# A change to a kernel

A Trainium2 kernel in Tile. Each change is traced through the code before it is run; then its result is given, and at the end why.

## The inputs

From the reference program:

~~~python
kernel_name = 'mk_conv_attn_hybrid_d2_conv_nhwc96_b0d37e'
~~~

The reference program's inputs, by name, type and shape:

~~~text
x: float32 [4, 64, 64, 96]
L0_conv_ln_gamma: float32 [96]
L0_conv_ln_beta: float32 [96]
L0_conv_W_in: float32 [96, 4896]
L0_conv_b_in: float32 [4896]
L0_conv_W_out: float32 [96, 96]
L0_conv_b_out: float32 [96]
L1_attn_Wqkv: float32 [96, 288]
L1_attn_bqkv: float32 [288]
L1_attn_Wff: float32 [96, 96]
L1_attn_bff: float32 [96]
L1_ffn_W1: float32 [384, 96]
L1_ffn_b1: float32 [384]
L1_ffn_W2: float32 [96, 384]
L1_ffn_b2: float32 [96]
~~~

## The kernel

This version passes the check below. Lines that stand in the diff are not repeated here, as marked.

~~~python
from contextlib import ExitStack
import concourse.bass as bass
import concourse.tile as tile
from concourse import mybir
from concourse.masks import make_identity
from concourse._compat import with_exitstack
F32 = mybir.dt.float32
F32R = mybir.dt.float32r
F16 = mybir.dt.float16
F8 = mybir.dt.float8e5
AF = mybir.ActivationFunctionType
ALU = mybir.AluOpType
AX = mybir.AxisListType
P = 128
B, H, W, C = 4, 64, 64, 96
L = H * W
S = 16
CA = C + 1
# ... lines 19 to 26 stand in the diff
D = C // HEADS
# ... lines 28 to 33 stand in the diff
    tc: tile.TileContext,
    x: bass.AP,
    ln_gamma: bass.AP,
    ln_beta: bass.AP,
    w_in: bass.AP,
    b_in: bass.AP,
    w_out: bass.AP,
    b_out: bass.AP,
    wqkv: bass.AP,
    bqkv: bass.AP,
    wff: bass.AP,
    bff: bass.AP,
    w1: bass.AP,
    b1: bass.AP,
    w2: bass.AP,
    b2: bass.AP,
    out: bass.AP,
):
    nc = tc.nc
    PSUM = bass.MemoryType.PSUM
# ... lines 54 to 72 stand in the diff
        load_x(0, i)
    ident = const.tile([P, P], F32, name="ident")
    make_identity(nc, ident)
    ones = const.tile([P, P], F32, name="ones")
    nc.gpsimd.memset(ones, 1.0)
    mhalf = const.tile([P, G], F32, name="mhalf")
    nc.gpsimd.memset(mhalf, -0.5)
    fold = const.tile([P, 32], F32, name="fold")
# ... lines 81 to 90 stand in the diff
        out=hmask, in_=hmask, compare_op=ALU.is_ge, fill=0.0, base=0,
        pattern=[[-D, HEADS], [0, D]], channel_multiplier=1,
    )
    nc.gpsimd.affine_select(
        out=hmask, in_=hmask, compare_op=ALU.is_ge, fill=0.0, base=D - 1,
        pattern=[[D, HEADS], [0, D]], channel_multiplier=-1,
    )
    gam = const.tile([C, 1], F32, name="gam")
    nc.scalar.dma_start(gam, ln_gamma.unsqueeze(1))
    bet = const.tile([C, 1], F32, name="bet")
    nc.scalar.dma_start(bet, ln_beta.unsqueeze(1))
    prologue = ExitStack()
    stage = prologue.enter_context(tc.tile_pool(name="stage", bufs=1))
    def split_weights(dst, src, lo_engine):
        nc.scalar.copy(dst[0:C, 0], src)
        lo_engine.tensor_tensor(dst[0:C, 1], src, dst[0:C, 0].bitcast(F32), ALU.subtract)
        v = dst.bitcast(F32)
        nc.sync.dma_start(v[C:P, 0], v[64:C, 0])
# ... lines 109 to 114 stand in the diff
        nc.scalar.dma_start(b_dug[:, k : k + 1], b_in[k * C : (k + 1) * C].unsqueeze(1))
# ... lines 116 to 123 stand in the diff
        row = stage.tile([1, C * S], F32, tag="row", name=f"row_{c0}")
        nc.scalar.dma_start(row, b_in[c0 : c0 + C * S].unsqueeze(0))
        rowp = stage.tile([1, NCG, S, 32], F32, tag="rowp", name=f"rowp_{c0}")
        nc.gpsimd.tensor_copy(rowp, row.rearrange("k (g c s) -> k g s c", g=NCG, s=S))
        per_cg = []
        for cg in range(NCG):
            t = const.tile([P, 3, NSH * P], F32R, tag=f"w{k}{cg}", name=f"w{k}{cg}")
            src = raw[:, cg * 32 * S : (cg + 1) * 32 * S].rearrange("k (c s) -> k s c", s=S)
            split_weights(
                t.rearrange("k n (s c) -> k n s c", s=S), src, nc.vector if cg % 2 else nc.gpsimd
            )
# ... lines 135 to 146 stand in the diff
    nc.scalar.dma_start(w_o[C:CA, :], b_out.unsqueeze(0))
    w_qkv = const.tile([CA, 3 * C], F32, name="w_qkv")
    nc.scalar.dma_start(w_qkv[0:C, :], wqkv)
    nc.scalar.dma_start(w_qkv[C:CA, :], bqkv.unsqueeze(0))
    w_ff = const.tile([C, C], F32, name="w_ff")
    nc.scalar.dma_start(w_ff, wff)
# ... lines 153 to 159 stand in the diff
    nc.scalar.dma_start(kvff[C:CA, :], bff.unsqueeze(0))
    w1_q = const.tile([C, HID], F8, name="w1_q")
    w2_q = const.tile([P, NK, C], F8, name="w2_q")
    b1_q = const.tile([P, NK], F32, name="b1_q")
    b2_q = const.tile([P, C], F32, name="b2_q")
    w1_sb = stage.tile([P, NK, C], F32, name="w1_sb")
# ... lines 166 to 173 stand in the diff
    nc.vector.tensor_copy(w1_q, w1_ps, saturate=False)
# ... lines 175 to 181 stand in the diff
    nc.vector.tensor_copy(b1_q, b1_8)
    b2_sb = stage.tile([P, C], F32, name="b2_sb")
    nc.scalar.dma_start(b2_sb, b2.partition_broadcast(P))
    b2_8 = stage.tile([P, C], F8, name="b2_8")
    nc.vector.tensor_copy(b2_8, b2_sb, saturate=False)
# ... lines 187 to 471 stand in the diff
    "L1_ffn_b1", "L1_ffn_W2", "L1_ffn_b2",
]
_OUTS = [((B, H, W, C), "float32")]
def kernel(**inputs):
    import numpy as _np
    import concourse.bacc as _bacc
    import concourse.tile as _tile
    from concourse import mybir as _mybir
    from concourse.bass_utils import run_bass_kernel_spmd as _run
    nc = _bacc.Bacc("TRN2", target_bir_lowering=False, num_devices=1)
    arrays, args = {}, []
    for name in _INS:
        a = _np.ascontiguousarray(inputs[name])
        arrays[f"in_{name}_dram"] = a
        args.append(nc.dram_tensor(f"in_{name}_dram", a.shape, _mybir.dt.from_np(a.dtype), kind="ExternalInput").ap())
    for i, (shape, dtype) in enumerate(_OUTS):
        dt = _mybir.dt.from_np(_np.dtype(dtype))
        args.append(nc.dram_tensor(f"out_{i}_dram", shape, dt, kind="ExternalOutput").ap())
    with _tile.TileContext(nc) as tc:
        conv_attn_hybrid_kernel(tc, *args)
    r = _run(nc, [arrays], core_ids=[0])
    got = tuple(r.results[0][f"out_{i}_dram"] for i in range(len(_OUTS)))
    return got[0]
~~~

## The check

Each version is built for the chip and then run in the instruction-level simulator with its race detector on. The run must end, and the outputs must be finite and agree with the reference within bounds. A version can fail by a data race, a semaphore race, a deadlock, NaN or inf, wrong values, a read of memory that it has not written, or a refusal by the build. The simulator fills memory that was never written with NaN and refuses most reads of bytes that still belong to an earlier tile. Tile gives a tile its slot at its first write; tiles of one tag take their slots in the order in which the code first writes them, while other ready work may be reordered; a deadlock over slots is found when the kernel is built.

## Change 1, to the kernel above

~~~diff
--- before.py
+++ after.py
@@ -19,8 +19,10 @@
 J = 4
 TC = P * J
 NCH = L // TC
+N = B * NCH
 NCG = C // 32
 NSH = S // 4
+NT = NCG * NSH
 G = 32
 GR = C // G
 HEADS = 6
@@ -28,6 +30,10 @@
 HID = 4 * C
 NK = HID // P
 A0, B0, C0 = 3 * C, 3 * C + C * S, 3 * C + 2 * C * S
+FRONT = -22
+GN0, GN_EVERY = 22, 6
+FFN0 = 15
+DRAIN_EVERY = 2
 @with_exitstack
 def conv_attn_hybrid_kernel(
     ctx: ExitStack,
@@ -54,19 +60,19 @@
     const = ctx.enter_context(tc.tile_pool(name="const", bufs=1))
     big = ctx.enter_context(tc.tile_pool(name="big", bufs=2))
     small = ctx.enter_context(tc.tile_pool(name="small", bufs=4))
-    pab = ctx.enter_context(tc.tile_pool(name="pab", bufs=3, space=PSUM))
-    pc = ctx.enter_context(tc.tile_pool(name="pc", bufs=2, space=PSUM))
-    pm = ctx.enter_context(tc.tile_pool(name="pm", bufs=2, space=PSUM))
-    pg = ctx.enter_context(tc.tile_pool(name="pg", bufs=1, space=PSUM))
+    psum = ctx.enter_context(tc.tile_pool(name="psum", bufs=1, space=PSUM))
+    BANKS = {"A": 2, "B": 1, "C": 1, "Y": 1, "M": 2, "G": 1}
+    def bank(tag, shape, name):
+        return psum.tile(shape, F32, tag=tag, name=name, bufs=BANKS[tag])
     x_v = x.rearrange("b h w c -> b (h w c)").rearrange(
-        "b (i p j c) -> b i p j c", i=NCH, p=P, j=J
+        "b (i j p c) -> b i p j c", i=NCH, p=P, j=J
     )
     out_v = out.rearrange("b h w c -> b (h w c)").rearrange(
-        "b (i p j c) -> b i p j c", i=NCH, p=P, j=J
+        "b (i j p c) -> b i p j c", i=NCH, p=P, j=J
     )
     xt = {}
     def load_x(b, i):
-        t = big.tile([P, J, C], F32, tag="x", name=f"x_{b}_{i}", bufs=2 * NCH + 2)
+        t = big.tile([P, J, C], F32, tag="x", name=f"x_{b}_{i}", bufs=2 * NCH + 5)
         nc.sync.dma_start(t, x_v[b, i])
         xt[b, i] = t
     for i in range(NCH):
@@ -81,10 +87,6 @@
     nc.gpsimd.tensor_tensor(fold, ident[:, 0:32], ident[:, 32:64], ALU.add)
     nc.gpsimd.tensor_tensor(fold, fold, ident[:, 64:96], ALU.add)
     nc.gpsimd.tensor_tensor(fold, fold, ident[:, 96:128], ALU.add)
-    sel = const.tile([P, NCG, C], F32, name="sel")
-    nc.gpsimd.memset(sel, 0.0)
-    for cg in range(NCG):
-        nc.gpsimd.tensor_copy(sel[:, cg, cg * 32 : (cg + 1) * 32], fold)
     hmask = const.tile([C, HEADS, D], F32, name="hmask")
     nc.gpsimd.memset(hmask, D ** -0.5)
     nc.gpsimd.affine_select(
@@ -109,6 +111,22 @@
         nc.sync.dma_start(v[C:P, 1], v[64:C, 1])
         nc.sync.dma_start(v[0:64, 2], v[0:64, 0])
         nc.sync.dma_start(v[64:P, 2], v[0:64, 1])
+    def split_rows(xs, xl, lo):
+        nc.sync.dma_start(xl[0:64, :].bitcast(F32), lo[0:64, :].bitcast(F32))
+        nc.sync.dma_start(xl[64:P, :].bitcast(F32), lo[0:64, :].bitcast(F32))
+        nc.sync.dma_start(xs[C:P, :].bitcast(F32), lo[64:C, :].bitcast(F32))
+    def project(ps, wt, split):
+        xs, xl = split
+        for n, mv in enumerate((xs, xs, xl)):
+            nc.tensor.matmul(ps, lhsT=wt[:, n], rhs=mv, start=(n == 0), stop=(n == 2))
+    bets = stage.tile([P, 2], F32R, name="bets")
+    betl = stage.tile([P, 2], F32R, name="betl")
+    betlo = stage.tile([C, 2], F32R, name="betlo")
+    nc.scalar.copy(bets[0:C, :], bet.to_broadcast([C, 2]))
+    nc.vector.tensor_tensor(
+        betlo, bet.to_broadcast([C, 2]), bets[0:C, :].bitcast(F32), ALU.subtract
+    )
+    split_rows(bets, betl, betlo)
     w_dug = const.tile([P, 3, 3 * C], F32R, name="w_dug")
     b_dug = const.tile([C, 3], F32, name="b_dug")
     for k in range(3):
@@ -116,8 +134,13 @@
     raw = stage.tile([C, A0], F32, name="raw0")
     nc.scalar.dma_start(raw, w_in[:, 0:A0])
     split_weights(w_dug, raw, nc.vector)
+    bias_ps = bank("M", [P, 3, NCG, NSH, 2], "bias_ps")
+    dug_ps = bank("Y", [C, 3, 2], "dug_ps")
+    for k in range(3):
+        project(dug_ps[:, k], w_dug[:, :, k * C : (k + 1) * C], (bets, betl))
+    nc.vector.tensor_tensor(b_dug, b_dug, dug_ps[:, :, 0], ALU.add)
     w_bac, b_bac = [], const.tile([P, 3, NCG, NSH], F32, name="b_bac")
-    bias_ps = pm.tile([P, 3, NCG, NSH], F32, tag="pm", name="bias_ps")
+    brow_ps = bank("C", [P, 3, NCG, NSH], "brow_ps")
     for k, c0 in enumerate((B0, A0, C0)):
         raw = stage.tile([C, C * S], F32, name=f"raw_{c0}")
         nc.scalar.dma_start(raw, w_in[:, c0 : c0 + C * S])
@@ -135,12 +158,14 @@
             per_cg.append(t)
             for sh in range(NSH):
                 nc.tensor.matmul(
-                    bias_ps[:, k, cg, sh : sh + 1],
+                    brow_ps[:, k, cg, sh : sh + 1],
                     lhsT=rowp[:, cg, sh * 4 : (sh + 1) * 4, :].rearrange("k s c -> k (s c)"),
                     rhs=ones[0:1, 0:1], start=True, stop=True,
                 )
+                project(bias_ps[:, k, cg, sh], t[:, :, sh * P : (sh + 1) * P], (bets, betl))
         w_bac.append(per_cg)
-    nc.vector.tensor_copy(b_bac, bias_ps)
+    nc.vector.tensor_copy(b_bac, brow_ps)
+    nc.vector.tensor_tensor(b_bac, b_bac, bias_ps[:, :, :, :, 0], ALU.add)
     w_b, w_a, w_c = w_bac
     w_o = const.tile([CA, C], F32, name="w_o")
     nc.scalar.dma_start(w_o[0:C, :], w_out)
@@ -153,7 +178,7 @@
     w_qt = const.tile([CA, CA], F32, name="w_qt")
     nc.gpsimd.memset(w_qt[C:CA, :], 0.0)
     nc.gpsimd.memset(w_qt[C:CA, C:CA], 1.0)
-    t_ps = pm.tile([C, CA], F32, tag="pm", name="wq_ps")
+    t_ps = bank("A", [C, CA], "wq_ps")
     nc.tensor.transpose(t_ps, w_qkv[:, 0:C], ident[:CA, :CA])
     nc.vector.tensor_copy(w_qt[0:C, :], t_ps)
     kvff = const.tile([CA, C], F32, name="kvff")
@@ -166,8 +191,8 @@
     nc.scalar.dma_start(w1_sb, w1.rearrange("(m p) k -> p m k", p=P))
     w2_sb = stage.tile([C, HID], F32, name="w2_sb")
     nc.scalar.dma_start(w2_sb, w2)
-    w1_ps = pm.tile([C, HID], F32, tag="pm", name="w1_ps")
-    w2_ps = pm.tile([P, NK, C], F32, tag="pm", name="w2_ps")
+    w1_ps = bank("A", [C, HID], "w1_ps")
+    w2_ps = bank("B", [P, NK, C], "w2_ps")
     for m in range(NK):
         nc.tensor.transpose(w1_ps[:, m * P : (m + 1) * P], w1_sb[:, m, :], ident)
         nc.tensor.transpose(w2_ps[:, m, :], w2_sb[:, m * P : (m + 1) * P], ident[:C, :C])
@@ -175,7 +200,7 @@
     nc.vector.tensor_copy(w2_q, w2_ps, saturate=False)
     b1_sb = stage.tile([NK, P], F32, name="b1_sb")
     nc.scalar.dma_start(b1_sb, b1.rearrange("(m p) -> m p", p=P))
-    b1_ps = pm.tile([P, NK], F32, tag="pm", name="b1_ps")
+    b1_ps = bank("A", [P, NK], "b1_ps")
     nc.tensor.transpose(b1_ps, b1_sb, ident[:NK, :NK])
     b1_8 = stage.tile([P, NK], F8, name="b1_8")
     nc.vector.tensor_copy(b1_8, b1_ps, saturate=False)
@@ -187,285 +212,472 @@
     nc.vector.tensor_copy(b2_q, b2_8)
     prologue.close()
     work = ctx.enter_context(tc.tile_pool(name="work", bufs=2))
-    yg_t, xa_t = [], []
+    yg = const.tile([CA, TC], F32, name="yg")
+    nc.gpsimd.memset(yg[C:CA, :], 1.0)
+    xa_t = []
     for r in range(2):
-        t = const.tile([CA, TC], F32, tag=f"yg{r}", name=f"yg{r}")
-        nc.gpsimd.memset(t[C:CA, :], 1.0)
-        yg_t.append(t)
         t = const.tile([P, J, CA], F32, tag=f"xa{r}", name=f"xa{r}")
         nc.gpsimd.memset(t[:, :, C:CA], 1.0)
         xa_t.append(t)
+    acc = bank("G", [P, 512], "acc")
+    gram_ps = acc[0:CA, 0:CA]
+    gs_ps = acc[0:1, 128:512]
+    gq_ps = acc[32:33, 128:512]
+    nc.vector.memset(acc, 0.0)
     def rsqrt(dst, var, eps):
         nc.gpsimd.tensor_scalar(dst, var, eps, None, ALU.add)
         nc.gpsimd.tensor_tensor(dst, dst, mhalf[:, : dst.shape[1]], ALU.pow)
-    def layer_norm(dst, src, eps, nm):
-        st = small.tile([P, J, 6], F32, tag="st", name=f"st_{nm}")
-        mv = small.tile([P, J, 2], F32, tag="mv", name=f"mv_{nm}")
-        for j in range(J):
-            nc.vector.bn_stats(st[:, j, :], src[:, j, :])
-        for j in range(J):
-            nc.vector.bn_aggr(mv[:, j, :], st[:, j, :])
-        rstd = small.tile([P, J], F32, tag="rstd", name=f"rstd_{nm}")
-        rsqrt(rstd, mv[:, :, 1], eps)
-        for j in range(J):
-            nc.vector.tensor_scalar(
-                dst[:, j, 0:C], src[:, j, :], mv[:, j, 0:1], rstd[:, j : j + 1],
-                ALU.subtract, ALU.mult,
-            )
+    class LayerNorm:
+        def __init__(self, eps, nm):
+            self.eps, self.nm = eps, nm
+        def stats(self, src):
+            st = small.tile([P, J, 6], F32, tag="st", name=f"st_{self.nm}")
+            self.mv = small.tile([P, J, 2], F32, tag="mv", name=f"mv_{self.nm}")
+            for j in range(J):
+                nc.vector.bn_stats(st[:, j, :], src[:, j, :])
+            for j in range(J):
+                nc.vector.bn_aggr(self.mv[:, j, :], st[:, j, :])
+        def rstd(self):
+            self.r = small.tile([P, J], F32, tag="rstd", name=f"rstd_{self.nm}")
+            rsqrt(self.r, self.mv[:, :, 1], self.eps)
+        def apply(self, dst, src):
+            nmr = small.tile([P, J], F32, tag="nmr", name=f"nmr_{self.nm}")
+            nc.vector.scalar_tensor_tensor(
+                nmr, self.mv[:, :, 0], -1.0, self.r, ALU.mult, ALU.mult
+            )
+            for j in range(J):
+                nc.scalar.activation(
+                    dst[:, j, 0:C], src[:, j, :], AF.Identity,
+                    bias=nmr[:, j : j + 1], scale=self.r[:, j : j + 1],
+                )
+        def apply_vector(self, dst, src):
+            for j in range(J):
+                nc.vector.tensor_scalar(
+                    dst[:, j, 0:C], src[:, j, :], self.mv[:, j, 0:1], self.r[:, j : j + 1],
+                    ALU.subtract, ALU.mult,
+                )
     gnm, gnr = {}, {}
     inv_n = 1.0 / (L * GR)
+    def by_group(t):
+        return t.unsqueeze(1).unsqueeze(3).to_broadcast([P, J, G, GR])
+    def grouped(t):
+        return t.rearrange("p j (g r) -> p j g r", r=GR)
     def group_sum(ps, dst):
         nc.vector.tensor_reduce(
             dst, ps.rearrange("p (j g r) -> p g j r", j=J, g=G), AX.XY, ALU.add
         )
-    def gn_mean(b):
-        ps = pm.tile([P, J * C], F32, tag="pm", name=f"gns_{b}")
+    def flat(t):
+        return t.rearrange("p j c -> p (j c)")
+    def gn_first():
+        b = 0
+        ps = bank("M", [P, J * C], "gns")
         for i in range(NCH):
             nc.tensor.matmul(
-                ps, lhsT=ones, rhs=xt[b, i].rearrange("p j c -> p (j c)"),
-                start=(i == 0), stop=(i == NCH - 1),
-            )
-        m = small.tile([P, G], F32, tag="gnm", name=f"gnm_{b}", bufs=2)
+                ps, lhsT=ones, rhs=flat(xt[b, i]), start=(i == 0), stop=(i == NCH - 1)
+            )
+        m = small.tile([P, G], F32, tag="gnm", name="gnm_0", bufs=2)
         group_sum(ps, m)
         nc.vector.tensor_scalar_mul(m, m, inv_n)
         gnm[b] = m
-    def gn_var(b):
-        ps = pm.tile([P, J * C], F32, tag="pm", name=f"gnq_{b}")
+        ps = bank("M", [P, J * C], "gnq")
         for i in range(NCH):
-            t = big.tile([P, J, C], F32, tag="gn", name=f"gv_{b}_{i}")
-            nc.gpsimd.tensor_tensor(
-                t.rearrange("p j (g r) -> p j g r", r=GR),
-                xt[b, i].rearrange("p j (g r) -> p j g r", r=GR),
-                gnm[b].unsqueeze(1).unsqueeze(3).to_broadcast([P, J, G, GR]),
-                ALU.subtract,
-            )
+            t = work.tile([P, J, C], F32, tag="xc", name=f"xc_{b}_{i}", bufs=1)
+            nc.gpsimd.tensor_tensor(grouped(t), grouped(xt[b, i]), by_group(m), ALU.subtract)
             sq = work.tile([P, J * C], F32, tag="sq", name=f"sq_{b}_{i}", bufs=1)
-            nc.scalar.activation(sq, t.rearrange("p j c -> p (j c)"), AF.Square)
+            nc.scalar.activation(sq, flat(t), AF.Square)
             nc.tensor.matmul(ps, lhsT=ones, rhs=sq, start=(i == 0), stop=(i == NCH - 1))
-        v = small.tile([P, G], F32, tag="gnv", name=f"gnv_{b}", bufs=2)
+        v = small.tile([P, G], F32, tag="gnv", name="gnv_0", bufs=2)
         group_sum(ps, v)
         nc.vector.tensor_scalar_mul(v, v, inv_n)
-        r = small.tile([P, G], F32, tag="gnr", name=f"gnr_{b}", bufs=2)
+        r = small.tile([P, G], F32, tag="gnr", name="gnr_0", bufs=2)
         rsqrt(r, v, 1e-5)
         gnr[b] = r
-    def conv_front(b, i):
-        t = big.tile([P, J, C], F32, tag="gn", name=f"gn_{b}_{i}")
-        nc.gpsimd.tensor_tensor(
-            t.rearrange("p j (g r) -> p j g r", r=GR),
-            xt[b, i].rearrange("p j (g r) -> p j g r", r=GR),
-            gnm[b].unsqueeze(1).unsqueeze(3).to_broadcast([P, J, G, GR]),
-            ALU.subtract,
-        )
-        nc.gpsimd.tensor_tensor(
-            t.rearrange("p j (g r) -> p j g r", r=GR),
-            t.rearrange("p j (g r) -> p j g r", r=GR),
-            gnr[b].unsqueeze(1).unsqueeze(3).to_broadcast([P, J, G, GR]),
-            ALU.mult,
-        )
-        layer_norm(t, t, 1e-3, f"c_{b}_{i}")
-        ps = pm.tile([C, J, P], F32, tag="pm", name=f"xnt_ps_{b}_{i}")
-        for j in range(J):
-            nc.tensor.transpose(ps[:, j, :], t[:, j, :], ident)
-        xn = work.tile([C, TC], F32, tag="xn", name=f"xn_{b}_{i}", bufs=1)
-        nc.scalar.activation(
-            xn.rearrange("c (p j) -> c j p", j=J), ps, AF.Identity, bias=bet, scale=gam
-        )
-        xs = work.tile([P, TC], F32R, tag="xs", name=f"xs_{b}_{i}")
-        lo = work.tile([C, TC], F32R, tag="lo", name=f"lo_{b}_{i}", bufs=1)
-        xl = work.tile([P, TC], F32R, tag="xl", name=f"xl_{b}_{i}")
-        nc.scalar.copy(xs[0:C, :], xn)
-        nc.vector.tensor_tensor(lo, xn, xs[0:C, :].bitcast(F32), ALU.subtract)
-        nc.sync.dma_start(xl[0:64, :].bitcast(F32), lo[0:64, :].bitcast(F32))
-        nc.sync.dma_start(xl[64:P, :].bitcast(F32), lo[0:64, :].bitcast(F32))
-        nc.sync.dma_start(xs[C:P, :].bitcast(F32), lo[64:C, :].bitcast(F32))
-        split[b, i] = xs, xl
-    split, rep = {}, {}
-    gate, ysum, state = {}, {}, {}
-    def project(pool, tag, nm, b, i, wt, m):
-        xs, xl = split[b, i]
-        ps = pool.tile([m, TC], F32, tag=tag, name=f"{nm}_{b}_{i}")
-        for n, mv in enumerate((xs, xs, xl)):
-            nc.tensor.matmul(ps, lhsT=wt[:, n], rhs=mv, start=(n == 0), stop=(n == 2))
-        return ps
-    def conv_gate(b, i):
-        d_ps = project(pab, "pab", "dps", b, i, w_dug[:, :, 2 * C :], C)
-        d = work.tile([C, TC], F32, tag="d", name=f"d_{b}_{i}", bufs=1)
-        nc.scalar.activation(d, d_ps, AF.Identity, bias=b_dug[:, 2:3])
-        u_ps = project(pab, "pab", "ups", b, i, w_dug[:, :, 0:C], C)
-        du = work.tile([C, TC], F32, tag="du", name=f"du_{b}_{i}", bufs=1)
-        nc.vector.scalar_tensor_tensor(du, u_ps, b_dug[:, 0:1], d, ALU.add, ALU.mult)
-        ps = project(pab, "pab", "gps", b, i, w_dug[:, :, C : 2 * C], C)
-        g = work.tile([C, TC], F32, tag="gate", name=f"gate_{b}_{i}")
-        nc.scalar.activation(g, ps, AF.Sigmoid, bias=b_dug[:, 1:2])
-        gate[b, i] = g
-        for cg in range(NCG):
-            for nm, src in (("d4", d), ("du4", du)):
-                t = work.tile([P, TC], F32, tag=nm, name=f"{nm}_{b}_{i}_{cg}", bufs=4)
-                for s in range(4):
-                    nc.sync.dma_start(t[s * 32 : (s + 1) * 32, :], src[cg * 32 : (cg + 1) * 32, :])
-                rep[nm, b, i, cg] = t
-    def conv_main(b, i, cg):
-        nm = f"{b}_{i}_{cg}"
-        d4, du4 = rep.pop(("d4", b, i, cg)), rep.pop(("du4", b, i, cg))
-        def proj(pool, wt, sh, n, tag):
-            return project(pool, tag, f"{n}{sh}_{cg}", b, i, wt[cg][:, :, sh * P : (sh + 1) * P], P)
-        bu = []
-        for sh in range(NSH):
-            b_ps = proj(pab, w_b, sh, "bps", "pab")
-            t = work.tile([P, TC], F32, tag="bu", name=f"bu{sh}_{nm}", bufs=4)
-            nc.scalar.activation(t, b_ps, AF.Identity, bias=b_bac[:, 0, cg, sh : sh + 1])
-            nc.gpsimd.tensor_tensor(t, t, du4, ALU.mult)
-            bu.append(t)
-        st = state.get((b, cg))
-        st_new = small.tile([P, NSH], F32, tag=f"state{cg}", name=f"state_{nm}", bufs=2)
-        ys = work.tile([P, TC], F32, tag="ys", name=f"ys_{nm}", bufs=4)
-        ch = []
-        for sh in range(NSH):
-            a_ps = proj(pab, w_a, sh, "aps", "pab")
-            da = work.tile([P, TC], F32, tag="da", name=f"da{sh}_{nm}")
+    steps = {}
+    def at(step, fn, *args):
+        steps.setdefault(step, []).append((fn, args))
+    def group_norm(b, s0):
+        v = {}
+        def first():
+            v["c_ps"] = bank("M", [P, J * C], f"gnc_ps_{b}")
+            nc.tensor.matmul(v["c_ps"], lhsT=ones, rhs=flat(xt[b, 0]), start=True, stop=True)
+        def centre():
+            v["c"] = small.tile([P, G], F32, tag="gnc", name=f"gnc_{b}", bufs=2)
+            group_sum(v["c_ps"], v["c"])
+            nc.vector.tensor_scalar_mul(v["c"], v["c"], 1.0 / (TC * GR))
+            nc.vector.memset(acc[0:33, 128:512], 0.0)
+        def sub(n):
+            t = work.tile([P, J, C], F32, tag="xc", name=f"xc_{b}_{n}", bufs=1)
+            nc.gpsimd.tensor_tensor(grouped(t), grouped(xt[b, n]), by_group(v["c"]), ALU.subtract)
+            v["t"] = t
+        def square(n):
+            sq = work.tile([P, J * C], F32, tag="sq", name=f"sq_{b}_{n}", bufs=1)
+            nc.scalar.activation(sq, flat(v["t"]), AF.Square)
+            v["sq"] = sq
+        def sums(n):
+            last = n == NCH - 1
+            nc.tensor.matmul(
+                gs_ps, lhsT=ones[:, 0:1], rhs=flat(v["t"]), start=False, stop=last,
+                skip_group_check=True,
+            )
+            nc.tensor.matmul(
+                gq_ps, lhsT=ones[:, 0:1], rhs=v["sq"], start=False, stop=last,
+                skip_group_check=True,
+            )
+        def reduce():
+            t = small.tile([33, G], F32, tag="gsq", name=f"gsq_{b}", bufs=2)
+            group_sum(gs_ps, t[0:1, :])
+            group_sum(gq_ps, t[32:33, :])
+            v["s"] = t
+        def spread():
+            v["m_ps"] = []
+            for k in range(2):
+                r = slice(32 * k, 32 * k + 1)
+                ps = bank("M", [P, G], f"gnm_ps{k}_{b}")
+                nc.tensor.matmul(ps, lhsT=ones[r, :], rhs=v["s"][r, :], start=True, stop=True)
+                v["m_ps"].append(ps)
+        def moments():
+            m = small.tile([P, G], F32, tag="gnm", name=f"gnm_{b}", bufs=2)
+            w = small.tile([P, G], F32, tag="gnv", name=f"gnv_{b}", bufs=2)
+            dm = small.tile([P, G], F32, tag="gnd", name=f"gnd_{b}", bufs=2)
+            nc.vector.tensor_scalar_mul(dm, v["m_ps"][0], inv_n)
+            nc.vector.tensor_tensor(m, dm, v["c"], ALU.add)
+            nc.vector.tensor_tensor(dm, dm, dm, ALU.mult)
             nc.vector.scalar_tensor_tensor(
-                da, a_ps, b_bac[:, 1, cg, sh : sh + 1], d4, ALU.add, ALU.mult
-            )
-            h = work.tile([P, TC], F32, tag="h", name=f"h{sh}_{nm}", bufs=3)
+                w, v["m_ps"][1], inv_n, dm, ALU.mult, ALU.subtract
+            )
+            gnm[b], v["w"] = m, w
+        def root():
+            gnr[b] = small.tile([P, G], F32, tag="gnr", name=f"gnr_{b}", bufs=2)
+            rsqrt(gnr[b], v["w"], 1e-5)
+        at(s0 + GN0 - 6, first)
+        at(s0 + GN0 - 5, centre)
+        for n in range(NCH):
+            at(s0 + GN0 + GN_EVERY * n - 8, load_x, b, n)
+            at(s0 + GN0 + GN_EVERY * n, sub, n)
+            at(s0 + GN0 + GN_EVERY * n + 1, square, n)
+            at(s0 + GN0 + GN_EVERY * n + 2, sums, n)
+        e = s0 + GN0 + GN_EVERY * (NCH - 1) + 3
+        at(e, reduce)
+        at(e + 1, spread)
+        at(e + 2, moments)
+        at(e + 3, root)
+    split, rep, gate = {}, {}, {}
+    def front(b, i, s0):
+        nm = f"{b}_{i}"
+        v, ln = {}, LayerNorm(1e-3, f"c_{nm}")
+        def centre():
+            v["t"] = big.tile([P, J, C], F32, tag="z", name=f"z_{nm}")
+            nc.gpsimd.tensor_tensor(
+                grouped(v["t"]), grouped(xt[b, i]), by_group(gnm[b]), ALU.subtract
+            )
+        def scale():
+            nc.gpsimd.tensor_tensor(
+                grouped(v["t"]), grouped(v["t"]), by_group(gnr[b]), ALU.mult
+            )
+        def transpose():
+            v["ps"] = bank("M", [C, TC], f"xnt_ps_{nm}")
+            for j in range(J):
+                nc.tensor.transpose(v["ps"][:, j * P : (j + 1) * P], v["t"][:, j, :], ident)
+        def high():
+            v["xs"] = work.tile([P, TC], F32R, tag="xs", name=f"xs_{nm}")
+            nc.scalar.activation(v["xs"][0:C, :], v["ps"], AF.Copy, scale=gam)
+        def low():
+            lo = work.tile([C, TC], F32R, tag="lo", name=f"lo_{nm}", bufs=1)
+            v["xl"] = work.tile([P, TC], F32R, tag="xl", name=f"xl_{nm}")
+            nc.vector.scalar_tensor_tensor(
+                lo, v["ps"], gam, v["xs"][0:C, :].bitcast(F32), ALU.mult, ALU.subtract
+            )
+            split_rows(v["xs"], v["xl"], lo)
+            split[b, i] = v["xs"], v["xl"]
+        def copies(tag, src):
+            for cg in range(NCG):
+                t = work.tile([P, TC], F32, tag=tag, name=f"{tag}_{nm}_{cg}", bufs=5)
+                for q in range(4):
+                    nc.sync.dma_start(t[q * 32 : (q + 1) * 32, :], src[cg * 32 : (cg + 1) * 32, :])
+                rep[tag, b, i, cg] = t
+        def proj(k):
+            ps = v["ps"] = bank("M", [C, TC], f"dug{k}_ps_{nm}")
+            project(ps, w_dug[:, :, k * C : (k + 1) * C], split[b, i])
+        def d_out():
+            v["d"] = work.tile([C, TC], F32, tag="d", name=f"d_{nm}", bufs=1)
+            nc.scalar.activation(v["d"], v["ps"], AF.Identity, bias=b_dug[:, 2:3])
+            copies("d4", v["d"])
+        def du_out():
+            du = work.tile([C, TC], F32, tag="du", name=f"du_{nm}", bufs=1)
+            nc.vector.scalar_tensor_tensor(
+                du, v["ps"], b_dug[:, 0:1], v["d"], ALU.add, ALU.mult
+            )
+            copies("du4", du)
+        def gate_out():
+            gate[b, i] = work.tile([C, TC], F32, tag="gate", name=f"gate_{nm}")
+            nc.scalar.activation(gate[b, i], v["ps"], AF.Sigmoid, bias=b_dug[:, 1:2])
+        s = s0 + FRONT
+        at(s, centre)
+        at(s + 1, scale)
+        at(s + 5, lambda: ln.stats(v["t"]))
+        at(s + 6, ln.rstd)
+        at(s + 7, lambda: ln.apply(v["t"], v["t"]))
+        at(s + 10, transpose)
+        at(s + 11, high)
+        at(s + 11, low)
+        at(s + 14, proj, 2)
+        at(s + 15, d_out)
+        at(s + 15, proj, 0)
+        at(s + 16, du_out)
+        at(s + 16, proj, 1)
+        at(s + 17, gate_out)
+    state = {}
+    class Tile:
+        def __init__(self, k):
+            self.g, r = divmod(k, NT)
+            self.sh, self.cg = divmod(r, NCG)
+            self.b, self.i = divmod(self.g, NCH)
+            self.nm = f"{self.b}_{self.i}_{self.sh}_{self.cg}"
+            self.cols = slice(self.sh * P, (self.sh + 1) * P)
+        def proj(self, tag, wt):
+            ps = bank(tag, [P, TC], f"{tag}ps_{self.nm}")
+            project(ps, wt[self.cg][:, :, self.cols], split[self.b, self.i])
+            return ps
+        def bias(self, k):
+            return b_bac[:, k, self.cg, self.sh : self.sh + 1]
+        def b_proj(self):
+            self.b_ps = self.proj("B", w_b)
+        def b_copy(self):
+            self.bu = work.tile([P, TC], F32, tag="bu", name=f"bu_{self.nm}", bufs=4)
+            nc.scalar.activation(self.bu, self.b_ps, AF.Identity, bias=self.bias(0))
+        def b_mul(self):
+            nc.gpsimd.tensor_tensor(
+                self.bu, self.bu, rep["du4", self.b, self.i, self.cg], ALU.mult
+            )
+        def a_proj(self):
+            self.a_ps = self.proj("A", w_a)
+        def a_mul(self):
+            nc.vector.scalar_tensor_tensor(
+                self.a_ps, self.a_ps, self.bias(1), rep["d4", self.b, self.i, self.cg],
+                ALU.add, ALU.mult,
+            )
+        def scan(self):
+            self.h = work.tile([P, TC], F32, tag="h", name=f"h_{self.nm}", bufs=3)
             nc.vector.tensor_tensor_scan(
-                h, da, bu[sh], 0.0 if st is None else st[:, sh : sh + 1], ALU.mult, ALU.add
-            )
-            if i < NCH - 1:
-                nc.scalar.copy(st_new[:, sh : sh + 1], h[:, TC - 1 : TC])
-            c_ps = proj(pc, w_c, sh, "cps", "pc")
-            t = work.tile([P, TC], F32, tag="ch", name=f"ch{sh}_{nm}", bufs=3)
+                self.h, self.a_ps, self.bu,
+                0.0 if self.i == 0 else state[self.sh, self.cg], ALU.mult, ALU.add,
+            )
+        def keep(self):
+            if self.i < NCH - 1:
+                st = small.tile(
+                    [P, 1], F32, tag=f"state{self.sh}{self.cg}", name=f"state_{self.nm}", bufs=2
+                )
+                nc.scalar.copy(st, self.h[:, TC - 1 : TC])
+                state[self.sh, self.cg] = st
+        def c_proj(self):
+            self.c_ps = self.proj("C", w_c)
+        def c_mul(self):
+            self.ch = work.tile([P, TC], F32, tag="ch", name=f"ch_{self.nm}", bufs=6)
             nc.vector.scalar_tensor_tensor(
-                t, c_ps, b_bac[:, 2, cg, sh : sh + 1], h, ALU.add, ALU.mult
-            )
-            ch.append(t)
-            if sh:
-                nc.gpsimd.tensor_tensor(ys, ch[0] if sh == 1 else ys, t, ALU.add)
-        state[b, cg] = st_new
-        ysum[b, i, cg] = ys
-    gram, xat = {}, {}
-    def conv_tail(b, i):
-        y_ps = pm.tile([C, TC], F32, tag="pm", name=f"y_ps_{b}_{i}")
+                self.ch, self.c_ps, self.bias(2), self.h, ALU.add, ALU.mult
+            )
+    tiles = {}
+    y_ps = {}
+    def state_sum(b, i, sh):
+        g = b * NCH + i
+        if sh == 0:
+            y_ps[g] = bank("Y", [C, TC], f"y_ps_{b}_{i}")
         for cg in range(NCG):
             nc.tensor.matmul(
-                y_ps, lhsT=sel[:, cg, :], rhs=ysum.pop((b, i, cg)),
-                start=(cg == 0), stop=(cg == NCG - 1),
-            )
-        yg = yg_t[(b * NCH + i) % 2]
-        nc.vector.tensor_tensor(yg[0:C, :], y_ps, gate.pop((b, i)), ALU.mult)
-        yg_v = yg.rearrange("c (p j) -> c j p", j=J)
-        o_ps = pm.tile([P, J, C], F32, tag="pm", name=f"o_ps_{b}_{i}")
-        for j in range(J):
-            nc.tensor.matmul(o_ps[:, j, :], lhsT=yg_v[:, j, :], rhs=w_o, start=True, stop=True)
+                y_ps[g][cg * 32 : (cg + 1) * 32, :], lhsT=fold,
+                rhs=tiles.pop(g * NT + NCG * sh + cg).ch,
+                start=(sh == 0), stop=(sh == NSH - 1),
+                tile_position=(0, 32 * cg), skip_group_check=True,
+            )
+    xat = {}
+    def tail(b, i, s0):
+        nm = f"{b}_{i}"
+        v, ln = {}, LayerNorm(1e-5, f"a_{nm}")
+        t, xa = xt[b, i], xa_t[i % 2]
+        def gated():
+            nc.vector.tensor_tensor(
+                yg[0:C, :], y_ps.pop(b * NCH + i), gate.pop((b, i)), ALU.mult
+            )
+        def project_out():
+            ps = v["ps"] = bank("M", [P, J, C], f"o_ps_{nm}")
+            for j in range(J):
+                nc.tensor.matmul(
+                    ps[:, j, :], lhsT=yg[:, j * P : (j + 1) * P], rhs=w_o, start=True, stop=True
+                )
+        def residual():
+            nc.vector.tensor_tensor(t, v["ps"], t, ALU.add)
+        def gram():
+            ps = v["ps"] = bank("M", [CA, J, P], f"xat_ps_{nm}")
+            for j in range(J):
+                nc.tensor.transpose(ps[:, j, :], xa[:, j, :], ident)
+            for j in range(J):
+                nc.tensor.matmul(
+                    gram_ps, lhsT=xa[:, j, :], rhs=xa[:, j, :], start=False,
+                    stop=(i == NCH - 1 and j == J - 1), skip_group_check=True,
+                )
+        def keep():
+            xat[b, i] = big.tile([CA, J, P], F32, tag="xat", name=f"xat_{nm}", bufs=NCH + 2)
+            nc.scalar.copy(xat[b, i], v["ps"])
+        at(s0 + 1, gated)
+        at(s0 + 2, project_out)
+        at(s0 + 3, residual)
+        at(s0 + 4, lambda: ln.stats(t))
+        at(s0 + 5, ln.rstd)
+        at(s0 + 6, lambda: ln.apply(xa, t))
+        at(s0 + 7, gram)
+        at(s0 + 8, keep)
+    rmat = {}
+    def attn_matrix(b, s0):
+        v = {}
+        def gram_out():
+            v["g"] = work.tile([CA, CA], F32, tag="g_sb", name=f"g_sb_{b}", bufs=1)
+            nc.vector.tensor_copy(v["g"], gram_ps)
+            nc.vector.memset(gram_ps, 0.0)
+        def mm(shape, nm, lhsT, rhs):
+            v["ps"] = bank("M", shape, f"{nm}_ps_{b}")
+            nc.tensor.matmul(v["ps"], lhsT=lhsT, rhs=rhs, start=True, stop=True)
+        def gk():
+            mm([CA, C], "gk", v["g"], w_qkv[:, C : 2 * C])
+            v["gk"] = work.tile([CA, C], F32, tag="gk", name=f"gk_{b}", bufs=1)
+            nc.vector.tensor_copy(v["gk"], v["ps"])
+        def kv():
+            mm([C, C], "kv", w_qkv[:, 2 * C : 3 * C], v["gk"])
+            v["kv"] = work.tile([C, C], F32, tag="kv", name=f"kv_{b}", bufs=1)
+            nc.vector.tensor_tensor(
+                v["kv"], v["ps"], hmask.rearrange("p h d -> p (h d)"), ALU.mult
+            )
+        def ff():
+            mm([C, C], "f", v["kv"], w_ff)
+            nc.vector.tensor_copy(kvff[0:C, :], v["ps"])
+        def r():
+            mm([CA, C], "r", w_qt, kvff)
+            rmat[b] = work.tile([CA, C], F32, tag="rmat", name=f"rmat_{b}")
+            nc.vector.tensor_copy(rmat[b], v["ps"])
+        for n, fn in enumerate((gram_out, gk, kv, ff, r)):
+            at(s0 + 8 + n, fn)
+    def ffn(b, i, s0, drain):
+        nm = f"{b}_{i}"
+        v, ln = {}, LayerNorm(1e-5, f"f_{nm}")
         t = xt[b, i]
-        nc.vector.tensor_tensor(t, o_ps, t, ALU.add)
-        xa = xa_t[(b * NCH + i) % 2]
-        layer_norm(xa, t, 1e-5, f"a_{b}_{i}")
-        if i == 0:
-            gram[b] = pg.tile([CA, CA], F32, tag="gram", name=f"gram_{b}")
-        for j in range(J):
+        def attention():
+            ps = v["ps"] = bank("A" if drain else "M", [P, J, C], f"a_ps_{nm}")
+            xa = xat.pop((b, i))
+            for j in range(J):
+                nc.tensor.matmul(
+                    ps[:, j, :], lhsT=xa[:, j, :], rhs=rmat[b], start=True, stop=True
+                )
+        def residual():
+            nc.vector.tensor_tensor(t, v["ps"], t, ALU.add)
+        def apply():
+            v["xn"] = work.tile([P, J, C], F32, tag="xn2", name=f"xn2_{nm}", bufs=1)
+            (ln.apply_vector if drain else ln.apply)(v["xn"], t)
+        def transpose():
+            ps = bank("B" if drain else "M", [C, TC], f"xq_ps_{nm}")
+            for j in range(J):
+                nc.tensor.transpose(ps[:, j * P : (j + 1) * P], v["xn"][:, j, :], ident)
+            v["xq"] = work.tile([C, TC], F8, tag="xq", name=f"xq_{nm}")
+            nc.scalar.activation(v["xq"], ps, AF.Copy, saturate=False)
+        def hidden(m):
+            v["h", m] = bank(("C", "Y", "M")[m] if drain else "M", [P, TC], f"h_ps{m}_{nm}")
             nc.tensor.matmul(
-                gram[b], lhsT=xa[:, j, :], rhs=xa[:, j, :],
-                start=(i == 0 and j == 0), stop=(i == NCH - 1 and j == J - 1),
-            )
-        ps = pm.tile([CA, J, P], F32, tag="pm", name=f"xat_ps_{b}_{i}")
-        for j in range(J):
-            nc.tensor.transpose(ps[:, j, :], xa[:, j, :], ident)
-        xt_ = big.tile([CA, J, P], F32, tag="xat", name=f"xat_{b}_{i}", bufs=NCH + 1)
-        nc.scalar.copy(xt_, ps)
-        xat[b, i] = xt_
-    rmat = {}
-    def attn_matrix(b):
-        g_sb = work.tile([CA, CA], F32, tag="g_sb", name=f"g_sb_{b}", bufs=1)
-        nc.vector.tensor_copy(g_sb, gram.pop(b))
-        t_ps = pm.tile([CA, C], F32, tag="pm", name=f"gk_ps_{b}")
-        nc.tensor.matmul(t_ps, lhsT=g_sb, rhs=w_qkv[:, C : 2 * C], start=True, stop=True)
-        gk = work.tile([CA, C], F32, tag="gk", name=f"gk_{b}", bufs=1)
-        nc.vector.tensor_copy(gk, t_ps)
-        kv_ps = pm.tile([C, C], F32, tag="pm", name=f"kv_ps_{b}")
-        nc.tensor.matmul(kv_ps, lhsT=w_qkv[:, 2 * C : 3 * C], rhs=gk, start=True, stop=True)
-        kv = work.tile([C, C], F32, tag="kv", name=f"kv_{b}", bufs=1)
-        nc.vector.tensor_tensor(kv, kv_ps, hmask.rearrange("p h d -> p (h d)"), ALU.mult)
-        f_ps = pm.tile([C, C], F32, tag="pm", name=f"f_ps_{b}")
-        nc.tensor.matmul(f_ps, lhsT=kv, rhs=w_ff, start=True, stop=True)
-        nc.vector.tensor_copy(kvff[0:C, :], f_ps)
-        r_ps = pm.tile([CA, C], F32, tag="pm", name=f"r_ps_{b}")
-        nc.tensor.matmul(r_ps, lhsT=w_qt, rhs=kvff, start=True, stop=True)
-        r = work.tile([CA, C], F32, tag="rmat", name=f"rmat_{b}")
-        nc.vector.tensor_copy(r, r_ps)
-        rmat[b] = r
-    def attn_ffn(b, i):
-        nm = f"{b}_{i}"
-        t = xt.pop((b, i))
-        xa = xat.pop((b, i))
-        a_ps = pm.tile([P, J, C], F32, tag="pm", name=f"a_ps_{nm}")
-        for j in range(J):
-            nc.tensor.matmul(a_ps[:, j, :], lhsT=xa[:, j, :], rhs=rmat[b], start=True, stop=True)
-        nc.vector.tensor_tensor(t, a_ps, t, ALU.add)
-        xn = work.tile([P, J, C], F32, tag="xn2", name=f"xn2_{nm}", bufs=1)
-        layer_norm(xn, t, 1e-5, f"f_{nm}")
-        ps = pm.tile([C, J, P], F32, tag="pm", name=f"xq_ps_{nm}")
-        for j in range(J):
-            nc.tensor.transpose(ps[:, j, :], xn[:, j, :], ident)
-        xq = work.tile([C, J * P], F8, tag="xq", name=f"xq_{nm}")
-        nc.scalar.activation(xq, ps.rearrange("c j p -> c (j p)"), AF.Copy, saturate=False)
-        hr = work.tile([P, NK, TC], F16, tag="hr", name=f"hr_{nm}", bufs=1)
+                v["h", m], lhsT=w1_q[:, m * P : (m + 1) * P], rhs=v["xq"], start=True, stop=True
+            )
+        def relu(m):
+            if m == 0:
+                v["hq"] = work.tile([P, NK, TC], F8, tag="hq", name=f"hq_{nm}", bufs=1)
+            h16 = work.tile([P, TC], F16, tag="h16", name=f"h16_{m}_{nm}")
+            nc.scalar.copy(h16, v["h", m])
+            hr = work.tile([P, TC], F16, tag="hr", name=f"hr_{m}_{nm}")
+            nc.gpsimd.tensor_scalar(
+                hr, h16, b1_q[:, m : m + 1], 0.0, ALU.add, ALU.max
+            )
+            v["hr", m] = hr
+        def quant(m):
+            nc.scalar.activation(v["hq"][:, m, :], v["hr", m], AF.Copy, saturate=False)
+        def project_out():
+            ps = v["ps"] = bank("M", [P, J, C], f"y2_ps_{nm}")
+            for j in range(J):
+                for m in range(NK):
+                    nc.tensor.matmul(
+                        ps[:, j, :], lhsT=v["hq"][:, m, j * P : (j + 1) * P], rhs=w2_q[:, m, :],
+                        start=(m == 0), stop=(m == NK - 1),
+                    )
+        def round_out():
+            v["y16"] = work.tile([P, J, C], F16, tag="y16", name=f"y16_{nm}", bufs=1)
+            nc.scalar.copy(v["y16"], v["ps"])
+        def bias_out():
+            v["yb"] = work.tile([P, J, C], F16, tag="yb", name=f"yb_{nm}", bufs=1)
+            nc.gpsimd.tensor_tensor(
+                v["yb"], v["y16"], b2_q.unsqueeze(1).to_broadcast([P, J, C]), ALU.add
+            )
+        def store():
+            o = work.tile([P, J, C], F32, tag="o", name=f"o_{nm}", bufs=1)
+            nc.gpsimd.tensor_tensor(o, t, v["yb"], ALU.add)
+            nc.sync.dma_start(out_v[b, i], o)
+        at(s0, attention)
+        at(s0 + 1, residual)
+        at(s0 + 2, lambda: ln.stats(t))
+        at(s0 + 3, ln.rstd)
+        at(s0 + 4, apply)
+        at(s0 + 5, transpose)
         for m in range(NK):
-            h_ps = pm.tile([P, TC], F32, tag="pm", name=f"h_ps{m}_{nm}")
-            nc.tensor.matmul(
-                h_ps, lhsT=w1_q[:, m * P : (m + 1) * P], rhs=xq, start=True, stop=True
-            )
-            h16 = work.tile([P, TC], F16, tag="h16", name=f"h16_{m}_{nm}")
-            nc.scalar.copy(h16, h_ps)
-            nc.vector.tensor_scalar(
-                hr[:, m, :], h16, b1_q[:, m : m + 1], 0.0, ALU.add, ALU.max
-            )
-        hq = work.tile([P, NK, TC], F8, tag="hq", name=f"hq_{nm}", bufs=1)
-        nc.scalar.activation(hq, hr, AF.Copy, saturate=False)
-        y_ps = pm.tile([P, J, C], F32, tag="pm", name=f"y2_ps_{nm}")
-        for j in range(J):
-            for m in range(NK):
-                nc.tensor.matmul(
-                    y_ps[:, j, :], lhsT=hq[:, m, j * P : (j + 1) * P], rhs=w2_q[:, m, :],
-                    start=(m == 0), stop=(m == NK - 1),
-                )
-        y16 = work.tile([P, J, C], F16, tag="y16", name=f"y16_{nm}", bufs=1)
-        nc.scalar.copy(y16, y_ps)
-        yb = work.tile([P, J, C], F16, tag="yb", name=f"yb_{nm}", bufs=1)
-        nc.vector.tensor_tensor(
-            yb, y16, b2_q.unsqueeze(1).to_broadcast([P, J, C]), ALU.add
-        )
-        o = work.tile([P, J, C], F32, tag="o", name=f"o_{nm}", bufs=1)
-        nc.gpsimd.tensor_tensor(o, t, yb, ALU.add)
-        nc.sync.dma_start(out_v[b, i], o)
-    gn_mean(0)
-    gn_var(0)
-    conv_front(0, 0)
-    conv_gate(0, 0)
-    N = B * NCH
-    for g in range(N + NCH):
-        b, i = divmod(g, NCH)
-        if g < N:
-            conv_main(b, i, 0)
-        if 1 <= g <= N:
-            conv_tail(*divmod(g - 1, NCH))
-            if i == 0:
-                attn_matrix(b - 1)
-        if b + 1 < B and i == NCH - 2:
-            gn_mean(b + 1)
-        if g < N:
-            conv_main(b, i, 1)
-        if b >= 1:
-            attn_ffn(b - 1, i)
+            at(s0 + 6 + m, hidden, m)
+            at(s0 + 7 + m, relu, m)
+            at(s0 + 8 + m, quant, m)
+        at(s0 + 11, project_out)
+        at(s0 + 12, round_out)
+        at(s0 + 13, bias_out)
+        at(s0 + 14, store)
+    gn_first()
+    K = N * NT
+    for b in range(B):
+        for i in range(NCH):
+            s0 = (b * NCH + i) * NT
+            front(b, i, s0)
+            for sh in range(NSH):
+                at(s0 + NCG * (sh + 1), state_sum, b, i, sh)
+            at(s0 + NT, tail, b, i, s0 + NT)
+            if b < B - 1:
+                at(s0 + NCH * NT + FFN0, ffn, b, i, s0 + NCH * NT + FFN0, False)
+            else:
+                e = K + FFN0 + DRAIN_EVERY * i
+                at(e, ffn, b, i, e, True)
         if b + 1 < B:
-            for n in range(0 if i == 0 else i + 2, min(i + 3, NCH)):
-                load_x(b + 1, n)
-            if i == NCH - 2:
-                gn_var(b + 1)
-        if g + 1 < N:
-            conv_front(*divmod(g + 1, NCH))
-            conv_gate(*divmod(g + 1, NCH))
-        if g < N:
-            conv_main(b, i, 2)
+            group_norm(b + 1, b * NCH * NT)
+        at((b + 1) * NCH * NT, attn_matrix, b, (b + 1) * NCH * NT)
+    def call(step):
+        todo = steps.get(step, [])
+        n = 0
+        while n < len(todo):
+            fn, args = todo[n]
+            fn(*args)
+            n += 1
+    with tc.manual_schedule():
+        s = FRONT
+        while s < K or any(q >= s for q in steps):
+            for k in (s, s + 1, s + 2):
+                if 0 <= k < K and k not in tiles:
+                    tiles[k] = Tile(k)
+            if 0 <= s + 1 < K:
+                tiles[s + 1].a_proj()
+            if 0 <= s < K:
+                tiles[s].c_proj()
+            if 0 < s <= K:
+                last.keep()
+            if 0 <= s + 1 < K:
+                tiles[s + 1].b_mul()
+            if 0 <= s < K:
+                last = tiles[s]
+                last.scan()
+            if 0 <= s + 1 < K:
+                tiles[s + 1].a_mul()
+            if 0 <= s < K:
+                last.c_mul()
+            call(s)
+            if 0 <= s + 2 < K:
+                tiles[s + 2].b_proj()
+                tiles[s + 2].b_copy()
+            s += 1
 _INS = [
     "x", "L0_conv_ln_gamma", "L0_conv_ln_beta", "L0_conv_W_in", "L0_conv_b_in", "L0_conv_W_out",
     "L0_conv_b_out", "L1_attn_Wqkv", "L1_attn_bqkv", "L1_attn_Wff", "L1_attn_bff", "L1_ffn_W1",
~~~

### Trace

**Step 1. Hunks.**
1. New constants N, NT, FRONT, GN0, GN_EVERY, FFN0, DRAIN_EVERY.
2. PSUM becomes one pool: A 2, B 1, C 1, Y 1, M 2, G 1. Pixel order changes in `x_v` and `out_v`; x slots go 18 to 21.
3. `sel` is removed; `split_rows`, `project` and the beta tiles are added.
4. Beta is folded into `b_dug` and `b_bac`, through tags M, Y and C.
5. Prologue transposes move to A and B.
6. The main body becomes a step table: group norm through `acc`, `front`, `Tile`, `state_sum`, `tail`, `attn_matrix`, `ffn`, and a drain on A, B, C, Y and M.
7. The whole loop sits in `tc.manual_schedule()`.

**Step 2. PSUM size.** 2+1+1+1+2+1 = 8 banks. The widest tile is 512 fp32, or 2048 bytes, exactly one bank. It fits.

**Step 3. SBUF bytes per partition.**
- const: nine weight tiles 55296, `w_dug` 3456, yg 2048, xa 3136, rest about 5700; total about 69700.
- big: 21·1536 + 10·2048 + 2·1536 = 55808.
- small: about 3100.
- work: bu 8192, h 6144, ch 12288, d4 and du4 20480, xs/lo/xl 10240, d/du/gate 8192, FFN and the rest about 16500; total about 81900.

The sum is about 210500 against about 208 KiB. It fits by about 2.5 KB. `stage` is closed before `work` opens.

**Step 4. Beta fold.** Formerly xn = gam·z + bet. Now xs and lo split gam·z, and W·bet is added to the biases. `bets` rows 0:96 come from the copy and 96:128 from `lo[64:C]`; `betl` rows 0:128 come from two DMAs. All are written before `project` reads them. `dug_ps[:, :, 0]` is [C,3], matching `b_dug`. Groups in one bank follow one another, so a later start clears bits only of finished groups. Sound.

**Step 5. Bank G without start.** Does accumulation begin properly? `nc.vector.memset(acc, 0.0)` comes first and no matmul there has start. The Trainium skill's PSUM page says zero plus no `first_mm` gives the same answer whether a bit is set or clear. Gram uses columns 0:97 and the sums use 128:512. `gram_out` and `centre` zero their parts again. VectorE and TensorE accesses lie in one tile, so Tile orders them. Closed.

**Step 6. Scan pipeline.** At step s: a_proj(s+1), c_proj(s), scan(s), a_mul(s+1), c_mul(s), call(s), b_proj(s+2). A has two slots, and slot s-1 was read by scan(s-1) one step earlier. C was read by c_mul(s-1). `state` is kept one step later and read 12 steps later. `state_sum` at s0+3(sh+1) pops tiles whose ch was written by the step before. The four quadrants of `a_mul` and `scan` have one PSUM input each. Correct; but three 32-row outputs are used in `state_sum`, not four quadrants, each at its own column tile. Y is read by `gated` at s0+13 and rewritten at s0+15.

**Step 7. x lifetimes.** NCH = 8, so a batch is 96 steps. load_x(2,7) at 96+56 = 152 takes tile 2's slot, stored at 96+24+29 = 149. load_x(3,0) at 206 takes tile 3's, stored at 161. In order. Group norm root falls at 96b+70, before the front at 96b+74.

**Step 8. d4 slots.** `d_out` runs at s0-7 and writes three tiles; `bufs=5`. The previous chunk's three are read until a_mul at steps s0-4, s0-3 and s0-2. Six are wanted, five exist, so the third new d4 waits for a_mul(s0-3), later in program order. With per-engine order, does VectorE's way to step s0-4 need a later sync DMA? x loads fall at steps 2 or 8 mod 12 (call comes after a_mul) and are used by `sub` eight steps on, the one of chunk 0 already by `first` two steps on; the blocked interval is 5 to 8. No dependency returns, so this is only a stall per engine. Were the order global, it would already be a cycle.

**Step 9. Tag M, ordinary steps mod 12.** Held intervals: front 0-1, 4-5, 5-6, 6-7; tail 2-3, 7-8; ffn 3-4, 8 (same step), 9-10, 10-11, 11-0, 2-3. At step 3 both held tiles are freed by entries registered earlier than `attention`, which is appended last. Never above two. At step 112, `first` wants a third slot, freed by `residual` in the same call on VectorE, whose prior a_mul needs no PE work that is still to be issued. It stalls and resolves.

**Step 10. Tag M at `spread`.** For group_norm(2, 96): e = 96+22+42+3 = 163, so `spread` is at 164 and `moments` at 165. `spread` takes two M banks at once. What else wants M at 164?
- The tail begun at 156 runs gram at 163 and `keep` at 164.
- ffn(0,4) begins at 111+48 = 159; its `transpose` is at 164, with drain False, so it uses M.

The group_norm entries are registered at setup, so `spread` precedes both. m_ps0 takes the free slot; m_ps1 waits for `keep` on ScalarE, which depends only on transposes issued at 163. Then `xq_ps` needs a slot, and both belong to m_ps0 and m_ps1. Their only readers are in `moments`, at step 165.

**Step 11. Does VectorE reach `moments`?** In step 165 the order is `tiles[s + 1].a_proj()` for tile 166, then scan(165), `tiles[s + 1].a_mul()` for 166, c_mul(165), then `call(s)` with `moments`. a_mul(166) reads a_ps written by a_proj(166). On TensorE, a_proj(166) is written after the xq transposes of step 164. The chain is:
- the xq transposes wait for `moments`;
- `moments` is behind a_mul(166) on VectorE;
- a_mul(166) waits for a_proj(166);
- a_proj(166) is behind the xq transposes on TensorE.

That is a closed cycle if each engine keeps the written order, as `manual_schedule` suggests by name. At batch 0 (step 68) there is no ffn, so the cycle first closes at 164. It could be avoided if the builder moved a_proj(166) and c_proj(165), which c_mul(165) reads, ahead of the blocked transposes; the printed code does not show whether `manual_schedule` allows that.

**Step 12. Remaining places.** Drain: h tiles use C, Y and M, a_ps uses A, xq uses B, each read a step later. hr on GpSimd reads SBUF `h16`, not PSUM. yg is single, rewritten 12 steps on. `spread` reads `t[32:33]`, written by `reduce`; rows 1 to 31 are unread. `xs` and `xl` with two slots are last used at s0+11 and overwritten from s0+13. No fault.

**Step 13. Weighing.** Arithmetic, space and initialisation hold. The one fault is the M-slot cycle at step 164, with d4's five slots a second one if the order is global. Both are met at build time, before any value exists. The forecast is a deadlock over slots, with doubt resting on how freely the manual schedule may reorder.

Verdict before the run: it deadlocks (chance of passing: 36 in 100).

### Result

The version deadlocked.

~~~text
DeadlockException: Deadlock detected!
Tile xq_ps_0_4_6530 (needed by I-6531, InstMatmult from kernel.py::577) is waiting for a slot of tag 'M' of pool 'psum' (bufs=2); all of that tag's slots are held by gnm_ps0_2_6524, gnm_ps1_2_6526.
If the tiles on a line above must be live at the same time, raise bufs= for their tag or give some of them another tag.
  line 702, in kernel: with _tile.TileContext(nc) as tc:
~~~

## Trying a fix

Steps 10 and 11 of the trace found this fault. `gnm_ps0_2` and `gnm_ps1_2` hold both slots of tag 'M' at step 164, so `xq_ps_0_4` waits for `moments`, which step 165 places behind an `a_mul` needing TensorE. The repair has to read both tiles before that transpose.

~~~diff
--- before.py
+++ after.py
@@ -360,5 +360,5 @@
         at(e, reduce)
         at(e + 1, spread)
-        at(e + 2, moments)
+        at(e + 1, moments)
         at(e + 3, root)
     split, rep, gate = {}, {}, {}
~~~

`moments` now follows `spread` in step 164. The VectorE work before it needs only an `a_proj` issued earlier, and `gnm_ps1_2` waits only for `keep` on ScalarE, so both slots return before the xq transposes need one. Step 260 is mended alike. No tile or byte is added, and `root` still follows. The drain's single `hq` slot should only stall. Later slot waits and the numbers are still unseen, which is the remaining risk. Chance of passing: 73 in 100.

The patched version passed the check.

The run confirms that taking both sums out of their PSUM tiles in step 164 clears the wait, and the later slots resolve; the patched version was not run on a chip. The patch cures the fault for the check and gives up the one-step gap before `moments`. "has to read both tiles" overstates: holding one slot would also do. The VectorE work before it needs more than "only an `a_proj`": also `c_proj`, `bu` and `d4`.

## Why change 1 failed

The rule that decides the case comes from code and message: held tiles of a tag must leave a slot in turn for any tile whose write stands, on its own engine, ahead of work that their reader waits for, since the written order evidently stands within an engine. A tile that waits for the held slots only stalls if their readers wait, directly or through other work, neither for its write nor for work behind it on its engine, and do not stand behind it there themselves. Before the change, `gn_mean` and `gn_var` each held one `pm` tile and read it with `group_sum` in the same function, so nothing else of the tag was written before that read.

On a chip. The build stops while the instructions are being ordered, so no program exists and nothing reaches a chip.

The trace in hindsight. Steps 10 and 11 decided it: they name the tag, the waiting tile and both holders. The step number is not in the message and follows from the code; the recounts 163, 164, 165 and 159+5 = 164 hold.

Step 12 is false in a side remark: in the drain, "xq uses B, each read a step later". The `AF.Copy` activation stands in the same `transpose` function, so the tile in B is read in the same step.

Step 11 left open whether the builder might move a_proj of tile 166 ahead; the result settles that it did not. Step 8's conditional second cycle over d4 is in the patched version too, with `bufs=5` unchanged, and its pass fits the stall-only reading.

No step rested on left-out lines; step 11 rested on the name `manual_schedule`.

To carry over. When a hand-ordered pipeline holds tiles of one tag until a later read, count the slots that the other users of the tag need before that read, in the order in which the entries run. Then follow the reader's engine back to the blocked one.
